# A change to a kernel

A Trainium2 kernel in raw Bass. Each change is traced through the code before it is run; then its result is given, and at the end why.

## The inputs

The reference program's inputs, by name, type and shape:

~~~text
L0_attn_x: float32 [8, 512, 128]
L0_attn_wavelengths: float32 [128]
L0_attn_phase_bias: float32 [128]
L0_attn_Wq: float32 [128, 128]
L0_attn_bq: float32 [128]
L0_attn_Wk: float32 [128, 128]
L0_attn_bk: float32 [128]
L0_attn_Wv: float32 [128, 128]
L0_attn_bv: float32 [128]
L0_attn_Wo: float32 [128, 128]
L0_attn_bo: float32 [128]
L0_ffn_gate_w: float32 [8, 128]
L0_ffn_expert_w: float32 [8, 128, 128]
L1_attn_W_in: float32 [128, 512]
L1_attn_K_conv: float32 [4, 1, 256]
L1_attn_b_conv: float32 [256]
L1_attn_W_x: float32 [128, 96]
L1_attn_W_dt: float32 [64, 256]
L1_attn_b_dt: float32 [256]
L1_attn_A_log: float32 [256, 16]
L1_attn_D: float32 [256]
L1_attn_W_out: float32 [256, 128]
L1_attn_b_out: float32 [128]
L1_ffn_sim_matrix: float32 [128, 16]
L1_ffn_gates: float32 [16]
L1_ffn_q_proj: float32 [16, 128, 64]
L1_ffn_k_proj: float32 [16, 128, 64]
L1_ffn_v_proj: float32 [16, 128, 64]
L1_ffn_o_proj: float32 [16, 64, 128]
~~~

## The kernel

This version passes the check below. Parts that the changes do not touch are left out, as marked.

~~~python
from contextlib import ExitStack
import math
import numpy as np
import concourse.bass as bass
from concourse import mybir
F32 = mybir.dt.float32
BF16 = mybir.dt.bfloat16
ALU = mybir.AluOpType
ACT = mybir.ActivationFunctionType
AX = mybir.AxisListType.X
P = 128
NB = 8
L = 512
NT = L // P
E1 = 8
E2 = 16
HD = 64
NS = 16
DI = 256
NH = DI // P
DR = 64
W3 = 96
EPS = 1e-5
TINY = 1e-24
LOW = -3.0e38
ROUND = 1.5 * 2.0 ** 23
TURN = float(np.nextafter(np.float32(2 * math.pi), np.float32(0)))
HEAD = 64
RING = 4
LINKS_FFN, LINKS_ATT, LINKS_MIX, LINKS_SCAN = 26, 12, 40, 22
def seen(count):
    return count + HEAD
PAIRS = E2 // 2
def experts_at(r, b):
    base = 2 * NB * E1 + r * NB * (E2 + PAIRS)
    return base if isinstance(b, int) and b == 0 else b * (E2 + PAIRS) + (base - PAIRS)
def pairs_at(r, b):
    after = experts_at(r, b + 1) + E2
    return after - E2 if isinstance(b, int) and b == NB - 1 else after
def step(steps, slot, at):
    if slot in at:
        next(steps, None)
def finish(steps):
    for _ in steps:
        pass
def overlapped(eng, front, main, chain=None, links=0):
    finish(front(0, 0))
    with eng.Fori(0, NB // 2 - 1) as i:
        if chain:
            chain.enter(i, 2 * links)
        for par in range(2):
            main(2 * i + par, par, front(2 * i + (par + 1), 1 - par))
        if chain:
            chain.leave(NB // 2 - 1, 2 * links)
    main(NB - 2, 0, front(NB - 1, 1))
    main(NB - 1, 1, iter(()))
def overlapped3(eng, front, experts, back, chain=None, links=0):
    finish(front(0, 0))
    experts(0, 0, iter(()), front(1, 1))
    with eng.Fori(0, NB // 2 - 1) as i:
        if chain:
            chain.enter(i, 2 * links)
        for k in range(2):
            par = (k + 1) % 2
            experts(2 * i + (k + 1), par, back(2 * i + k, 1 - par), front(2 * i + (k + 2), 1 - par))
        if chain:
            chain.leave(NB // 2 - 1, 2 * links)
    experts(NB - 1, 1, back(NB - 2, 0), iter(()))
    finish(back(NB - 1, 1))
class Chain:
    def __init__(self, eng, sem):
        self.eng, self.sem, self.before, self.inside, self.done = eng, sem, 0, 0, 0
    def link(self, instruction):
        instruction.then_inc(self.sem, 1)
        self.done += 1
        self.eng.wait_ge(self.sem, self.before + self.inside + self.done)
    def enter(self, i, links):
        self.before, self.done = self.before + self.done, 0
        self.inside = i * links
    def leave(self, times, links):
        assert self.done == links, (self.done, links)
        self.before, self.inside, self.done = self.before + times * links, 0, 0
def macaron(nc, x, wl, phase, WqT, bq, WkT, bk, Wv, bv, WoT, bo, gateT, expT, W_in, K_conv, b_conv, W_x,
            W_dt, b_dt, A_log, D, W_out, b_out, sim, gates, wqkv, wo2, out):
    with ExitStack() as ctx:
        def sb(name, shape, dt=F32):
            return ctx.enter_context(nc.sbuf_tensor(name, shape, dt))
        progress = []
        def sem(name):
            s = ctx.enter_context(nc.semaphore(name))
            progress.append(s)
            return s
        def plain(name):
            return ctx.enter_context(nc.semaphore(name))
# ... lines 95 to 116 left out
        sig = sb("sig", [P, E2])
        wqkv_sb = sb("wqkv_sb", [P, E2, 3 * HD])
        wo2_sb = sb("wo2_sb", [P, E2 // 2, P])
        win_sb = sb("win_sb", [P, 2 * DI])
        wx_sb = sb("wx_sb", [P, DR + 2 * NS])
        wdt_sb = sb("wdt_sb", [DR, DI])
        wout_sb = sb("wout_sb", [P, NH, P])
        kc = sb("kc", [P, NH, 4])
        bcv = sb("bcv", [P, NH])
        bdt = sb("bdt", [P, NH])
        dhalf = sb("dhalf", [P, NH])
        A = sb("A", [P, NH, NS])
        bout_row = sb("bout_row", [P, P])
        stats = sb("stats", [P, NT * 6])
        mv = sb("mv", [P, NT, 2])
        ve = sb("ve", [P, NT])
        rstd = sb("rstd", [P, NT])
        nsq = sb("nsq", [P, NT])
        invn = sb("invn", [P, NT])
        xn = sb("xn", [P, NT, P])
        xnT = [sb(f"xnT{i}", [P, L]) for i in range(2)]
        lg, eq, pos, oh1, oh2, wts, rem = (sb(n, [P, NT, E2]) for n in ("lg", "eq", "pos", "oh1", "oh2", "wts", "rem"))
        m1, m2, p1, den, anyon = (sb(n, [P, NT]) for n in ("m1", "m2", "p1", "den", "anyon"))
        ex = sb("ex", [P, NT, E2])
        w3 = sb("w3", [P, NT, W3], BF16)
        wT3 = [sb(f"wT3{i}", [W3, L], BF16) for i in range(2)]
        xe = [sb(f"xe{i}", [P, L]) for i in range(RING)]
        both = sb("both", [P, 16, L])
        trn = [both[:, i, :] for i in range(2)]
        whole = [both[:, 2 + i, :] for i in range(2)]
        frac = both[:, 4:8, :]
        feat = both[:, 8:12, :]
        PT = both[:, 12:16, :]
        vext = sb("vext", [P, NT, P + 2])
        rden = sb("rden", [P, NT])
        qk_sb = sb("qk_sb", [P, NT, P])
        v2 = sb("v2", [P, NT, 2, HD])
        qT = sb("qT", [HD, L])
        kT = sb("kT", [HD, L])
        smax = sb("smax", [P, NT])
        nmax = sb("nmax", [P, NT])
        dens = sb("dens", [P, NT])
        prob = [sb(f"prob{i}", [P, L]) for i in range(2)]
        prT = [sb(f"prT{i}", [P, L]) for i in range(2)]
        at2 = sb("at2", [P, L])
        upad = sb("upad", [P, NH, L + 4])
        cv = sb("cv", [P, NH, L])
        th = sb("th", [P, NH, L])
        u2 = [sb(f"u2{i}", [P, NH, L]) for i in range(2)]
        thr = sb("thr", [P, NH, L])
        g2 = [sb(f"g2{i}", [P, NH, L]) for i in range(2)]
        dlt = sb("dlt", [DR, L])
        az = sb("az", [P, NH, L])
        ez = sb("ez", [P, NH, L])
        lz = sb("lz", [P, NH, L])
        dt_ = [sb(f"dt{i}", [P, NH, L]) for i in range(2)]
        du = [sb(f"du{i}", [P, NH, L]) for i in range(2)]
        bc_f = sb("bc_f", [P, NT, 32])
        bc_r = sb("bc_r", [P, NT, 32])
        bc3 = sb("bc3", [P, NT, W3], BF16)
        bcT3 = [sb(f"bcT3{i}", [W3, L], BF16) for i in range(2)]
        Bs = [sb(f"Bs{i}", [P, L]) for i in range(2)]
        dA = [both[:, i, :] for i in range(RING)]
        dB = [both[:, RING + i, :] for i in range(RING)]
        hs = [sb(f"hs{i}", [P, L]) for i in range(RING)]
        hc = [both[:, 2 * RING + i, :] for i in range(RING)]
        yt = both[:, 12:14, :]
        yg = both[:, 14:16, :]
        xb = xe[0]
        bank = [ctx.enter_context(nc.psum_tensor(f"bank{i}", [P, L], F32)) for i in range(8)]
        x_in = plain("x_in")
        w_in = plain("w_in")
        set_pool, set_dve, set_pe, set_act = (plain(n) for n in ("set_pool", "set_dve", "set_pe", "set_act"))
        chain_dve = plain("chain_dve")
        chain_pool = plain("chain_pool")
        layer_done = plain("layer_done")
        stored = plain("stored")
        ln_var = sem("ln_var")
        ln_rstd = sem("ln_rstd")
        xn_made = sem("xn_made")
        xT_ps = sem("xT_ps")
        xT_sb = sem("xT_sb")
        nsq_made = sem("nsq_made")
        invn_made = sem("invn_made")
        lg_ps = sem("lg_ps")
        w3_made = sem("w3_made")
        wT_ps = sem("wT_ps")
        wT_sb = sem("wT_sb")
        bc_ps = sem("bc_ps")
        xe_made = sem("xe_made")
        xe_used = sem("xe_used")
        acc_ps = sem("acc_ps")
        acc_used = sem("acc_used")
        ex_in = sem("ex_in")
        ex_out = sem("ex_out")
        qk_ps, turn_used, frac_made, feat_made, v_ps, v_made, s_ps, p_made = (
            sem(n) for n in ("qk_ps", "turn_used", "frac_made", "feat_made", "v_ps", "v_made", "s_ps", "p_made"))
        qkv_sb, qkT_ps, qkT_sb, sc_ps, nmax_made, prob_made, pT_ps, pT_sb, at_ps, at_sb = (
            sem(n) for n in ("qkv_sb", "qkT_ps", "qkT_sb", "sc_ps", "nmax_made", "prob_made", "pT_ps", "pT_sb", "at_ps", "at_sb"))
        pj_ps, pj_used, u_sb, conv_made, th_made, thr_made, gates_made, ln_made, delta_made, bc_rows_ps, bc3_made, \
            bcT_ps, bcT_sb, B_ps, B_sb, C_ps, dA_made, dB_made, h_made, hc_made, hc_used, yg_made, cv_free, dlt_sb, ez_used = (
                sem(n) for n in ("pj_ps", "pj_used", "u_sb", "conv_made", "th_made", "thr_made", "gates_made",
                                 "ln_made", "delta_made", "bc_rows_ps", "bc3_made", "bcT_ps", "bcT_sb", "B_ps", "B_sb",
                                 "C_ps", "dA_made", "dB_made", "h_made", "hc_made", "hc_used", "yg_made", "cv_free",
                                 "dlt_sb", "ez_used"))
        loads = [
            (wq_sb[:], WqT), (wk_sb[:], WkT), (wv_sb[:], Wv), (wo_sb[:], WoT),
            (cols[:, 0:1], wl.unsqueeze(1)), (cols[:, 1:2], phase.unsqueeze(1)), (cols[:, 2:3], bq.unsqueeze(1)),
            (cols[:, 3:4], bk.unsqueeze(1)), (cols[:, 4:5], bv.unsqueeze(1)),
            (bo_row[:], bo.unsqueeze(0).to_broadcast([P, P])),
            (bout_row[:], b_out.unsqueeze(0).to_broadcast([P, P])),
            (sig[:], gates.unsqueeze(0).to_broadcast([P, E2])),
            (gate_sb[:], gateT), (exp_sb[:], expT), (sim_sb[:], sim), (wqkv_sb[:], wqkv), (wo2_sb[:], wo2),
            (win_sb[:], W_in), (wx_sb[:], W_x), (wdt_sb[:], W_dt),
            (wout_sb[:], W_out.rearrange("(h p) c -> p h c", p=P)),
            (kc[:], K_conv),
            (bcv[:], b_conv.rearrange("(h p) -> p h", p=P)), (bdt[:], b_dt.rearrange("(h p) -> p h", p=P)),
            (dhalf[:], D.rearrange("(h p) -> p h", p=P)), (A[:], A_log.rearrange("(h p) n -> p h n", p=P)),
        ]
        LOADED = 16 * len(loads)
        xr = x.rearrange("b (j p) c -> b p j c", p=P)
        outr = out.rearrange("b (j p) c -> b p j c", p=P)
        def tile(b, j):
            return xs[:, bass.ds(b * L + j * P, P)]
        def seq(b):
            return xs[:, bass.ds(b * L, L)]
        def layer_end(eng, k):
            eng.drain().then_inc(layer_done, 1)
            eng.wait_ge(layer_done, 4 * (k + 1))
        block = ctx.enter_context(nc.Block())
        @block.sync
        def _(sp):
            for s in progress:
                sp.sem_inc(s, HEAD)
            with nc.allow_non_contiguous_dma(reason="small vectors, one element to a partition"):
                for b in range(NB):
                    sp.dma_start(xs[:, b * L:(b + 1) * L].rearrange("p (j c) -> p j c", j=NT), xr[b]).then_inc(x_in, 16)
                    if b == 0:
                        for dst, src in loads:
                            sp.dma_start(dst, src).then_inc(w_in, 16)
            for b in range(NB):
                sp.wait_ge(acc_used, seen(5 * NB + b + 1))
                sp.dma_start(outr[b], xs[:, b * L:(b + 1) * L].rearrange("p (j c) -> p j c", j=NT)).then_inc(stored, 16)
            sp.wait_ge(stored, 16 * NB)
        @block.gpsimd
        def _(pool):
            chain = Chain(pool, chain_pool)
            chain.link(pool.memset(ident[:], 0.0))
            pool.affine_select(out=ident[:], in_=ident[:], compare_op=ALU.not_equal, fill=1.0, base=0,
                               pattern=[[-1, P]], channel_multiplier=1).then_inc(set_pool, 1)
            pool.memset(ones[:], 1.0).then_inc(set_pool, 1)
            pool.memset(half_neg[:], -0.5).then_inc(set_pool, 1)
            chain.link(pool.memset(causal[:], 0.0))
            pool.affine_select(out=causal[:], in_=causal[:], compare_op=ALU.is_ge, fill=LOW, base=0,
                               pattern=[[-1, P]], channel_multiplier=1).then_inc(set_pool, 1)
            chain.link(pool.memset(pick32[:], 0.0))
            for part in range(3):
                chain.link(pool.affine_select(out=pick32[:], in_=pick32[:], compare_op=ALU.not_equal, fill=1.0,
                                              base=-32 * part, pattern=[[-1, 32]], channel_multiplier=1))
            pool.iota(rev[:], pattern=[[0, NT], [-1, E2]], base=E2, channel_multiplier=0,
                      allow_small_or_imprecise_dtypes=True).then_inc(set_pool, 1)
            for m in (upad[:, :, 0:1], upad[:, :, L + 1:L + 4], w3[:], bc3[:]):
                chain.link(pool.memset(m, 0.0))
            pool.memset(vext[:, :, P:P + 2], 1.0).then_inc(set_pool, 1)
            pool.wait_ge(set_dve, 3)
            pool.wait_ge(set_pool, 6)
            pool.tensor_tensor(simn[:], simq[:], half_neg[:], ALU.pow).then_inc(set_pool, 1)
            layer_end(pool, 0)
            def rstd_of(g):
                pool.wait_ge(ln_var, seen(g + 1))
                pool.tensor_tensor(rstd[:], ve[:], half_neg[:, 0:NT], ALU.pow).then_inc(ln_rstd, 1)
            def invn_of(n):
                pool.wait_ge(nsq_made, seen(n + 1))
                pool.tensor_tensor(invn[:], nsq[:], half_neg[:, 0:NT], ALU.pow).then_inc(invn_made, 1)
            def norms(layer):
                with pool.Fori(0, NB) as b:
                    rstd_of(layer * NB + b)
                    if layer in (3, 5):
                        invn_of((layer // 4) * NB + b)
            def scan(layer):
                def front(b, par):
                    rstd_of(layer * NB + b)
                    yield
                def main(b, par, ahead):
                    pool.wait_ge(gates_made, seen(NH * (b + 1)))
                    for s in range(NS):
                        pool.wait_ge(B_sb, seen(b * NS + s + 1))
                        for h in range(NH):
                            k = NH * s + h
                            pool.wait_ge(h_made, seen(b * NS * NH + k + 1 - RING))
                            pool.tensor_tensor(dB[k % RING], du[par][:, h, :], Bs[s % 2][:], ALU.mult).then_inc(dB_made, 1)
                        step(ahead, s, (0,))
                overlapped(pool, front, main)
            for layer in range(6):
                if layer == 4:
                    scan(layer)
                else:
                    norms(layer)
                layer_end(pool, layer + 1)
        @block.scalar
        def _(act):
            act.wait_ge(w_in, LOADED)
            act.activation(sig[:], sig[:], ACT.Exp, scale=-1.0).then_inc(set_act, 1)
            act.activation(A[:], A[:], ACT.Exp).then_inc(set_act, 1)
            act.wait_ge(set_pe, 1)
            act.activation(wvo[:], bank[0][:, 0:P], ACT.Copy).then_inc(set_act, 1)
            layer_end(act, 0)
            def xT_copy(g, par, reader=None, count=None):
                act.wait_ge(xT_ps, seen(g + 1))
                if reader is not None:
                    act.wait_ge(reader, seen(count))
                act.activation(xnT[par][:], bank[0][:], ACT.Copy).then_inc(xT_sb, 1)
            def wT_copy(n, par, spreads):
                act.wait_ge(wT_ps, seen(n + 1))
                act.wait_ge(bc_ps, seen(spreads))
                act.activation(wT3[par][:], bank[1][0:W3, 0:L // 2].bitcast(BF16), ACT.Copy).then_inc(wT_sb, 1)
            def ffn(layer, r):
                with act.Fori(0, NB // 2) as i:
                    for par in range(2):
                        b = 2 * i + par
                        n = r * NB + b
                        xT_copy(layer * NB + b, par, xe_made, (n - 1) * E1)
                        act.wait_ge(ex_in, seen(n + 1))
                        act.activation(ex[:, :, 0], m2[:], ACT.Exp).then_inc(ex_out, 1)
                        wT_copy(n, par, (n - 1) * E1)
            def attention(layer):
                def front(b, par):
                    xT_copy(layer * NB + b, par, v_ps, b - 1)
                    yield
                    act.wait_ge(s_ps, seen(NT * b))
                    for k in range(4):
                        act.wait_ge(frac_made, seen(4 * b + k + 1))
                        act.activation(feat[:, k, :], frac[:, k, :], ACT.Sin, scale=TURN).then_inc(feat_made, 1)
                    yield
                def main(b, par, ahead):
                    act.wait_ge(acc_ps, seen(b))
                    for k in range(NT):
                        act.wait_ge(s_ps, seen(NT * b + k + 1))
                        act.activation(PT[:, k, :], bank[2 + k % 2][:], ACT.Exp, scale=1.0 / math.sqrt(P)).then_inc(p_made, 1)
                        step(ahead, k, (0,))
                    finish(ahead)
                overlapped(act, front, main)
            def routed(layer, r):
                def front(b, par):
                    n = r * NB + b
                    if isinstance(b, int) and b < 2:
                        xT_copy(layer * NB + b, par)
                    else:
                        xT_copy(layer * NB + b, par, xe_made, experts_at(r, b - 1) + 1)
                    act.wait_ge(ex_in, seen(2 * NB + n + 1))
                    act.activation(ex[:], lg[:], ACT.Exp).then_inc(ex_out, 1)
                    yield
                    wT_copy(2 * NB + n, par, experts_at(r, 0) if isinstance(b, int) and b < 2 else pairs_at(r, b - 2) + PAIRS)
                    yield
                def back(b, par):
                    n = r * NB + b
                    act.wait_ge(qkT_ps, seen(n + 1))
                    act.activation(qT[:], bank[0][0:HD, :], ACT.Copy).then_inc(qkT_sb, 1)
                    act.activation(kT[:], bank[0][HD:P, :], ACT.Copy).then_inc(qkT_sb, 1)
                    for t in range(NT):
                        w = (t + 1) * P
                        act.wait_ge(nmax_made, seen(NT * n + t + 1))
                        act.wait_ge(pT_ps, seen(NT * n + t - 1))
                        act.activation(prob[t % 2][:, 0:w], bank[6][:, 0:w], ACT.Exp, bias=nmax[:, t:t + 1],
                                       scale=HD ** -0.5, accum_out=dens[:, t:t + 1]).then_inc(prob_made, 1)
                        act.wait_ge(pT_ps, seen(NT * n + t + 1))
                        act.wait_ge(at_ps, seen(NT * n + t - 1))
                        act.activation(prT[t % 2][:, 0:w], bank[0][:, 0:w], ACT.Copy).then_inc(pT_sb, 1)
                    act.wait_ge(at_ps, seen(NT * (n + 1)))
                    act.activation(at2[:], bank[7][:], ACT.Copy).then_inc(at_sb, 1)
                    yield
                def experts(b, par, behind, ahead):
                    finish(behind)
                    next(ahead, None)
                    act.wait_ge(xe_used, seen(experts_at(r, b) + E2))
                    for h in range(2):
                        qkv = bank[4 + h][:, 0:2 * 3 * HD].rearrange("p (j c) -> p j c", j=2)
                        act.activation(qk_sb[:, 2 * h:2 * h + 2, :], qkv[:, :, 0:P], ACT.Copy).then_inc(qkv_sb, 1)
                        for d in range(2):
                            act.activation(v2[:, 2 * h:2 * h + 2, d, :], qkv[:, :, P:3 * HD], ACT.Copy).then_inc(qkv_sb, 1)
                    finish(ahead)
                overlapped3(act, front, experts, back)
            def scan(layer):
                def front(b, par):
                    xT_copy(layer * NB + b, par, pj_ps, 7 * (b - 2) + 5)
                    yield
                    U = 7 * b
                    for h in range(NH):
                        act.wait_ge(pj_ps, seen(U + h + 1))
                        act.wait_ge(conv_made, seen(NH * b - 1 + h))
                        act.activation(upad[:, h, 1:L + 1], bank[7][:], ACT.Copy).then_inc(pj_used, 1)
                        yield
                    act.wait_ge(gates_made, seen(NH * b))
                    for h in range(NH):
                        act.wait_ge(pj_ps, seen(U + 2 + h + 1))
                        act.activation(thr[:, h, :], bank[7][:], ACT.Tanh, scale=0.5).then_inc(thr_made, 1)
                        yield
                    for h in range(NH):
                        act.wait_ge(conv_made, seen(NH * b + h + 1))
                        act.activation(th[:, h, :], cv[:, h, :], ACT.Tanh, scale=0.5).then_inc(th_made, 1)
                        if h == 0:
                            yield
                            act.wait_ge(pj_ps, seen(U + 5))
                            act.activation(dlt[:], bank[7][0:DR, :], ACT.Copy).then_inc(pj_used, 1)
                        yield
                    act.wait_ge(bcT_ps, seen(b + 1))
                    act.activation(bcT3[par][:], bank[1][0:W3, 0:L // 2].bitcast(BF16), ACT.Copy).then_inc(bcT_sb, 1)
                    yield
                    for h in range(NH):
                        act.wait_ge(pj_ps, seen(U + 5 + h + 1))
                        act.activation(az[:, h, :], bank[7][:], ACT.Abs, bias=bdt[:, h:h + 1]).then_inc(ez_used, 1)
                        act.wait_ge(ez_used, seen(4 * b + 2 * h + 1))
                        act.activation(ez[:, h, :], az[:, h, :], ACT.Exp, scale=-1.0).then_inc(ez_used, 1)
                        yield
                    act.wait_ge(ez_used, seen(4 * b + 4))
                    for h in range(NH):
                        act.activation(lz[:, h, :], ez[:, h, :], ACT.Ln, bias=1.0).then_inc(ln_made, 1)
                    yield
                def main(b, par, ahead):
                    act.wait_ge(gates_made, seen(NH * (b + 1)))
                    for s in range(NS):
                        act.wait_ge(B_ps, seen(b * NS + s + 1))
                        act.wait_ge(dB_made, seen(NH * (b * NS + s - 1)))
                        act.activation(Bs[s % 2][:], bank[2][:], ACT.Copy).then_inc(B_sb, 1)
                        for h in range(NH):
                            k = NH * s + h
                            act.wait_ge(h_made, seen(b * NS * NH + k + 1 - RING))
                            act.activation(dA[k % RING], dt_[par][:, h, :], ACT.Exp, scale=A[:, h, s:s + 1]).then_inc(dA_made, 1)
                        step(ahead, s, (2, 3, 4, 5, 7, 8, 9, 10, 11, 12, 13, 14))
                    finish(ahead)
                overlapped(act, front, main)
            for layer, work in enumerate((lambda: ffn(0, 0), lambda: attention(1), lambda: ffn(2, 1),
                                          lambda: routed(3, 0), lambda: scan(4), lambda: routed(5, 1))):
                work()
                layer_end(act, layer + 1)
        @block.tensor
        def _(pe):
            pe.wait_ge(w_in, LOADED)
            pe.matmul(bank[0][:, 0:P], wv_sb[:], wo_sb[:], start=True, stop=True).then_inc(set_pe, 1)
            pe.wait_ge(set_dve, 2)
            pe.matmul(bank[1][:, 0:P], bv_wide[:], wo_sb[:], start=True, stop=True).then_inc(set_pe, 1)
            pe.wait_ge(set_pool, 2)
            pe.matmul(bank[2][:, 0:E2], ones[:], simq[:], start=True, stop=True).then_inc(set_pe, 1)
            layer_end(pe, 0)
            def xT(g):
                pe.wait_ge(xT_sb, seen(g))
                for j in range(NT):
                    pe.wait_ge(xn_made, seen(NT * g + j + 1))
                    m = pe.transpose(bank[0][:, j * P:(j + 1) * P], xn[:, j, :], ident[:])
                m.then_inc(xT_ps, 1)
            def logits(g, n, par, w, e):
                pe.wait_ge(xT_sb, seen(g + 1))
                pe.wait_ge(wT_sb, seen(n))
                for j in range(NT):
                    m = pe.matmul(bank[1][:, j * e:(j + 1) * e], xnT[par][:, j * P:(j + 1) * P], w[:, 0:e], start=True, stop=True)
                m.then_inc(lg_ps, 1)
            def transpose3(parts, ready, count, done):
                pe.wait_ge(ready, count)
                rows = bank[1][0:W3, 0:L // 2].bitcast(BF16)
                for j in range(NT):
                    m = pe.transpose(rows[:, j * P:(j + 1) * P], parts[:, j, :], identb[:])
                m.then_inc(done, 1)
            def experts(first, count, spread3, weight, banks, width, selector, beside):
                def bc(e):
                    pe.wait_ge(xe_made, seen(first + e - 1))
                    pe.matmul(bank[2 + e % 2][:], selector(e), spread3[:], start=True, stop=True).then_inc(bc_ps, 1)
                per = NT // len(banks)
                bc(0)
                for e in range(count):
                    if e + 1 < count:
                        bc(e + 1)
                    pe.wait_ge(xe_made, seen(first + e + 1))
                    for j in range(NT):
                        m = pe.matmul(banks[j // per][:, (j % per) * width:(j % per + 1) * width],
                                      xe[e % RING][:, j * P:(j + 1) * P], weight[:, e, :],
                                      start=(e == 0 and j % per == 0), stop=(e == count - 1 and j % per == per - 1))
                    m.then_inc(xe_used, 1)
                    beside(e)
            def routing(g, n, par, w, e):
                xT(g)
                yield
                logits(g, n, par, w, e)
                yield
                transpose3(w3, w3_made, seen(n + 1), wT_ps)
                yield
            def ffn(layer, r):
                def front(b, par):
                    return routing(layer * NB + b, r * NB + b, par, gate_sb, E1)
                def main(b, par, ahead):
                    n = r * NB + b
                    pe.wait_ge(wT_sb, seen(n + 1))
                    pe.wait_ge(acc_used, seen(layer * NB + b - 1))
                    experts(n * E1, E1, wT3[par], exp_sb, [bank[7 - par]], P, lambda e: pick[:, e, :],
                            lambda e: step(ahead, e, (2, 4)))
                    finish(ahead)
                overlapped(pe, front, main)
# ... lines 513 to 527 left out
                def main(b, par, ahead):
                    for k in range(NT):
                        pe.wait_ge(feat_made, seen(4 * b + 4))
                        pe.wait_ge(p_made, seen(NT * b + k - 1))
                        for c in range(2):
                            m = pe.matmul(bank[2 + k % 2][:], feat[:, 2 + c, k * P:(k + 1) * P], feat[:, c, :],
                                          start=(c == 0), stop=(c == 1))
                        m.then_inc(s_ps, 1)
                        step(ahead, k, (0, 1))
                    pe.wait_ge(acc_used, seen(layer * NB + b))
                    pe.wait_ge(v_made, seen(b + 1))
                    for k in range(NT):
                        pe.wait_ge(p_made, seen(NT * b + k + 1))
                        for j in range(NT):
                            m = pe.matmul(bank[(7, 1)[j // 2]][:, (j % 2) * (P + 2):(j % 2 + 1) * (P + 2)],
                                          PT[:, k, j * P:(j + 1) * P], vext[:, k, :],
                                          start=(k == 0 and j % 2 == 0), stop=(k == NT - 1 and j % 2 == 1))
                    m.then_inc(acc_ps, 1)
                    finish(ahead)
                overlapped(pe, front, main)
            def routed(layer, r):
                def front(b, par):
                    n = r * NB + b
                    if not (isinstance(b, int) and b < 2):
                        pe.wait_ge(pT_sb, seen(NT * (n - 1)))
                    yield from routing(layer * NB + b, 2 * NB + n, par, simn, E2)
                def back(b, par):
# ... lines 555 to 562 left out
                    def scores(t):
                        pe.wait_ge(prob_made, seen(NT * n + t))
                        s = bank[6]
                        q = qT[:, t * P:(t + 1) * P]
                        pe.matmul(s[:, t * P:(t + 1) * P], q, kT[:, t * P:(t + 1) * P], start=True, stop=False)
                        m = pe.matmul(s[:, t * P:(t + 1) * P], identb[:], causal[:], start=False, stop=True)
                        if t:
                            m = pe.matmul(s[:, 0:t * P], q, kT[:, 0:t * P], start=True, stop=True)
                        m.then_inc(sc_ps, 1)
# ... lines 572 to 574 left out
                    for t in range(NT):
                        pe.wait_ge(prob_made, seen(NT * n + t + 1))
                        pe.wait_ge(pT_sb, seen(NT * n + t))
                        for k in range(t + 1):
                            m = pe.transpose(bank[0][:, k * P:(k + 1) * P], prob[t % 2][:, k * P:(k + 1) * P], ident[:])
                        m.then_inc(pT_ps, 1)
                        if t + 1 < NT:
                            scores(t + 1)
                        yield
                        if t == 0:
                            pe.wait_ge(acc_used, seen(g))
                        pe.wait_ge(pT_sb, seen(NT * n + t + 1))
                        for k in range(t + 1):
                            m = pe.matmul(bank[7][:, t * P:(t + 1) * P], v2[:, k, :, :].rearrange("p a c -> p (a c)"),
                                          prT[t % 2][:, k * P:(k + 1) * P], start=(k == 0), stop=(k == t))
                        m.then_inc(at_ps, 1)
                        yield
                def pairs(b, par, beside):
                    pe.wait_ge(at_sb, seen(r * NB + b + 1))
                    experts(pairs_at(r, b), PAIRS, wT3[par], wo2_sb, [bank[7]], P,
                            lambda e: pick2[:, e, :, :].rearrange("p a c -> p (a c)"), beside)
                def middle(b, par, behind, ahead):
                    pe.wait_ge(wT_sb, seen(2 * NB + r * NB + b + 1))
                    pe.wait_ge(qkv_sb, seen(6 * (r * NB + b)))
                    def beside(e):
                        step(behind, e, range(0, 13))
                        step(ahead, e, (13, 15))
                    experts(experts_at(r, b), E2, wT3[par], wqkv_sb, [bank[4], bank[5]], 3 * HD, lambda e: pick[:, e, :], beside)
                    if not (isinstance(b, int) and b == 0):
                        pairs(b - 1, 1 - par, lambda e: step(ahead, e, (6,)))
                    finish(ahead)
                def last(b, par):
                    yield from back(b, par)
                    if isinstance(b, int) and b == NB - 1:
                        pairs(b, par, lambda e: None)
                overlapped3(pe, front, middle, last)
            def scan(layer):
                def front(b, par):
                    g = layer * NB + b
                    U = 7 * b
                    xT(g)
                    yield
                    pe.wait_ge(xT_sb, seen(g + 1))
                    pe.wait_ge(bcT_sb, seen(b))
                    for j in range(NT):
                        m = pe.matmul(bank[1][:, j * 32:(j + 1) * 32], xnT[par][:, j * P:(j + 1) * P], wx_sb[:, DR:DR + 32], start=True, stop=True)
                    m.then_inc(bc_rows_ps, 1)
                    pe.wait_ge(acc_used, seen(g - 1))
                    for k in range(2 * NH):
                        if k:
                            pe.wait_ge(pj_used, seen(U + k))
                        pe.matmul(bank[7][:], win_sb[:, k * P:(k + 1) * P], xnT[par][:], start=True, stop=True).then_inc(pj_ps, 1)
                        yield
                    pe.wait_ge(pj_used, seen(U + 4))
                    pe.matmul(bank[7][0:DR, :], wx_sb[:, 0:DR], xnT[par][:], start=True, stop=True).then_inc(pj_ps, 1)
                    yield
                    transpose3(bc3, bc3_made, seen(b + 1), bcT_ps)
                    yield
                    for h in range(NH):
                        pe.wait_ge(pj_used, seen(U + 5 + h))
                        pe.matmul(bank[7][:], wdt_sb[:, h * P:(h + 1) * P], dlt[:], start=True, stop=True).then_inc(pj_ps, 1)
                        yield
                def main(b, par, ahead):
                    pe.wait_ge(bcT_sb, seen(b + 1))
                    def spread(s):
                        pe.wait_ge(B_sb, seen(b * NS + s))
                        pe.matmul(bank[2][:], pick[:, s, :], bcT3[par][:], start=True, stop=True).then_inc(B_ps, 1)
                        pe.wait_ge(hc_made, seen(NH * (b * NS + s - 1)))
                        pe.matmul(bank[(3, 6)[s % 2]][:], pick[:, NS + s, :], bcT3[par][:], start=True, stop=True).then_inc(C_ps, 1)
                    spread(0)
                    for s in range(NS):
                        if s + 1 < NS:
                            spread(s + 1)
                        for h in range(NH):
                            k = NH * s + h
                            pe.wait_ge(hc_made, seen(b * NS * NH + k + 1))
                            if s == 0:
                                pe.wait_ge(yg_made, seen(NH * b))
                            pe.matmul(bank[4 + h][:], ident[:], hc[k % RING], start=(s == 0), stop=(s == NS - 1)).then_inc(hc_used, 1)
                        step(ahead, s, (1, 2, 3, 4, 6, 8, 9, 10, 12))
                    finish(ahead)
                    pe.wait_ge(pj_used, seen(7 * (b + 1) if isinstance(b, int) and b == NB - 1 else 7 * (b + 2)))
                    pe.wait_ge(yg_made, seen(NH * (b + 1)))
                    for j in range(NT):
                        for h in range(NH):
                            m = pe.matmul(bank[7][:, j * P:(j + 1) * P], yg[:, h, j * P:(j + 1) * P], wout_sb[:, h, :],
                                          start=(h == 0), stop=(h == NH - 1))
                    m.then_inc(acc_ps, 1)
                overlapped(pe, front, main)
            for layer, work in enumerate((lambda: ffn(0, 0), lambda: attention(1), lambda: ffn(2, 1),
                                          lambda: routed(3, 0), lambda: scan(4), lambda: routed(5, 1))):
                work()
                layer_end(pe, layer + 1)
        @block.vector
        def _(dve):
            chain = Chain(dve, chain_dve)
            link = chain.link
            def over(v, e):
                return v.unsqueeze(2).to_broadcast([P, NT, e])
            dve.wait_ge(w_in, LOADED)
            dve.tensor_tensor(simq[:], sim_sb[:], sim_sb[:], ALU.mult).then_inc(set_dve, 1)
            dve.tensor_copy(bv_wide[:], cols[:, 4:5].to_broadcast([P, P])).then_inc(set_dve, 1)
            link(dve.tensor_scalar(turn[:, 0:1], cols[:, 0:1], 1e-8, None, ALU.add))
            link(dve.reciprocal(turn[:, 0:1], turn[:, 0:1]))
            link(dve.tensor_scalar(turn[:, 0:1], turn[:, 0:1], 1.0 / (2 * math.pi), None, ALU.mult))
            link(dve.tensor_scalar(turn[:, 3:4], cols[:, 1:2], 1.0 / (2 * math.pi), None, ALU.mult))
            for k in range(2):
                link(dve.scalar_tensor_tensor(turn[:, 1 + k:2 + k], cols[:, 2 + k:3 + k], turn[:, 0:1], turn[:, 3:4], ALU.mult, ALU.add))
            link(dve.tensor_scalar(dhalf[:], dhalf[:], 0.5, None, ALU.mult))
            dve.wait_ge(set_act, 2)
            link(dve.tensor_scalar(sig[:], sig[:], 1.0, None, ALU.add))
            link(dve.reciprocal(sig[:], sig[:]))
            link(dve.tensor_scalar(A[:], A[:], -1.0, None, ALU.mult))
            dve.wait_ge(set_pe, 3)
            link(dve.tensor_tensor(brow[:], bank[1][:, 0:P], bo_row[:], ALU.add))
            dve.tensor_scalar(simq[:], bank[2][:, 0:E2], TINY, None, ALU.max).then_inc(set_dve, 1)
            dve.wait_ge(set_pool, 6)
            link(dve.tensor_copy(identb[:], ident[:]))
            link(dve.tensor_copy(pick[:], pick32[:].unsqueeze(2).to_broadcast([W3, 32, P])))
            link(dve.tensor_copy(pick2[:].rearrange("k e a c -> k (e a) c"), pick32[:, 0:E2].unsqueeze(2).to_broadcast([W3, E2, HD])))
            dve.wait_ge(set_pool, 7)
            link(dve.tensor_tensor(simn[:], simn[:], sim_sb[:], ALU.mult))
            layer_end(dve, 0)
            dve.wait_ge(x_in, 16 * NB)
            def norm(g, b):
                for j in range(NT):
                    last = dve.bn_stats(stats[:, 6 * j:6 * j + 6], tile(b, j))
                link(last)
                st = stats[:].rearrange("p (j k) -> p j k", k=6)
                dve.tensor_tensor(mv[:, :, 0], st[:, :, 1], st[:, :, 4], ALU.add)
                dve.tensor_tensor(mv[:, :, 1], st[:, :, 2], st[:, :, 5], ALU.add)
                link(dve.tensor_tensor(ve[:], st[:, :, 1], st[:, :, 4], ALU.subtract))
                dve.tensor_scalar(mv[:, :, 0], mv[:, :, 0], 0.5, None, ALU.mult)
                link(dve.scalar_tensor_tensor(ve[:], ve[:], 0.25, ve[:], ALU.mult, ALU.mult))
# ... lines 709 to 716 left out
            def argmax(v, top, onehot, e):
                link(dve.tensor_reduce(top, v, AX, ALU.max))
                link(dve.tensor_tensor(eq[:, :, 0:e], v, over(top, e), ALU.is_equal))
                link(dve.tensor_tensor(pos[:, :, 0:e], eq[:, :, 0:e], rev[:, :, 0:e], ALU.mult))
                link(dve.tensor_reduce(p1[:], pos[:, :, 0:e], AX, ALU.max))
                link(dve.tensor_tensor(onehot, rev[:, :, 0:e], over(p1[:], e), ALU.is_equal))
            def top_two(e):
                argmax(lg[:, :, 0:e], m1[:], oh1[:, :, 0:e], e)
                link(dve.scalar_tensor_tensor(rem[:, :, 0:e], oh1[:, :, 0:e], LOW, lg[:, :, 0:e], ALU.mult, ALU.add))
                argmax(rem[:, :, 0:e], m2[:], oh2[:, :, 0:e], e)
            def three_parts(v, r, parts, e, done):
                link(dve.tensor_copy(parts[:, :, 0:e], v))
                link(dve.tensor_tensor(r, v, parts[:, :, 0:e], ALU.subtract))
                link(dve.tensor_copy(parts[:, :, 32:32 + e], r))
                link(dve.tensor_tensor(r, r, parts[:, :, 32:32 + e], ALU.subtract))
                dve.tensor_copy(parts[:, :, 64:64 + e], r).then_inc(done, 1)
            def scale_tiles(first, count, what, beside):
                for e in range(count):
                    dve.wait_ge(bc_ps, seen(first + e + 1))
                    dve.wait_ge(xe_used, seen(first + e + 1 - RING))
                    dve.tensor_tensor(xe[e % RING][:], what, bank[2 + e % 2][:], ALU.mult).then_inc(xe_made, 1)
                    beside(e)
            def ffn(layer, r):
# ... lines 740 to 757 left out
                def main(b, par, ahead):
                    n = r * NB + b
                    dve.wait_ge(xT_sb, seen(layer * NB + b + 1))
                    scale_tiles(n * E1, E1, xnT[par][:], lambda e: step(ahead, e, (0, 1, 5, 6)))
                    finish(ahead)
                    dve.wait_ge(xe_used, seen((n + 1) * E1))
                    dve.scalar_tensor_tensor(seq(b), bank[7 - par][:], 0.5, seq(b), ALU.mult, ALU.add).then_inc(acc_used, 1)
# ... lines 765 to 784 left out
                def main(b, par, ahead):
                    for _ in range(3):
                        next(ahead, None)
                    dve.wait_ge(acc_ps, seen(b + 1))
                    for h in range(2):
                        pv = bank[(7, 1)[h]][:, 0:2 * (P + 2)].rearrange("p (j c) -> p j c", j=2)
                        link(dve.reciprocal(rden[:, 2 * h:2 * h + 2], pv[:, :, P]))
                    for j in range(NT):
                        o = (j % 2) * (P + 2)
                        m = dve.scalar_tensor_tensor(tile(b, j), bank[(7, 1)[j // 2]][:, o:o + P], rden[:, j:j + 1], tile(b, j), ALU.mult, ALU.add)
                    m.then_inc(acc_used, 1)
                    finish(ahead)
# ... lines 797 to 826 left out
                def back(b, par):
                    n = r * NB + b
                    for t in range(NT):
                        dve.wait_ge(sc_ps, seen(NT * n + t + 1))
                        link(dve.tensor_reduce(smax[:, t:t + 1], bank[6][:, 0:(t + 1) * P], AX, ALU.max))
                        dve.tensor_scalar(nmax[:, t:t + 1], smax[:, t:t + 1], -HD ** -0.5, None, ALU.mult).then_inc(nmax_made, 1)
                        yield
                    if isinstance(b, int) and b == NB - 1:
                        pairs(b, lambda e: None)
                def pairs(b, beside):
                    n = r * NB + b
                    first = pairs_at(r, b)
                    dve.wait_ge(at_sb, seen(n + 1))
                    scale_tiles(first, PAIRS, at2[:], beside)
                    link(dve.tensor_scalar(rden[:], dens[:], 2.0, None, ALU.mult))
                    link(dve.reciprocal(rden[:], rden[:]))
                    dve.wait_ge(xe_used, seen(first + PAIRS))
                    for j in range(NT):
                        m = dve.scalar_tensor_tensor(tile(b, j), bank[7][:, j * P:(j + 1) * P], rden[:, j:j + 1], tile(b, j), ALU.mult, ALU.add)
                    m.then_inc(acc_used, 1)
                def middle(b, par, behind, ahead):
                    def beside(e):
                        step(behind, e, (2, 4, 6, 8))
                        step(ahead, e, (10, 11))
                    dve.wait_ge(xT_sb, seen(layer * NB + b + 1))
                    scale_tiles(experts_at(r, b), E2, xnT[par][:], beside)
                    next(ahead, None)
                    if not (isinstance(b, int) and b == 0):
                        pairs(b - 1, lambda e: step(ahead, e, (2,)))
                    finish(ahead)
                overlapped3(dve, front, middle, back, chain, LINKS_MIX)
            def scan(layer):
                def front(b, par):
                    U = 7 * b
# ... lines 861 to 887 left out
                    for h in range(NH):
                        dve.wait_ge(pj_used, seen(U + 6 + h))
                        dve.wait_ge(ln_made, seen(NH * b + h + 1))
                        link(dve.tensor_tensor(dt_[par][:, h, :], dt_[par][:, h, :], lz[:, h, :], ALU.add))
                        dve.scalar_tensor_tensor(du[par][:, h, :], dt_[par][:, h, :], 0.5, u2[par][:, h, :], ALU.mult, ALU.mult).then_inc(gates_made, 1)
                        yield
                def main(b, par, ahead):
                    K = b * NS * NH
                    def times_C(k):
                        dve.wait_ge(h_made, seen(K + k + 1))
                        dve.wait_ge(C_ps, seen(b * NS + k // NH + 1))
                        dve.wait_ge(hc_used, seen(K + k + 1 - RING))
                        dve.tensor_tensor(hc[k % RING], hs[k % RING][:], bank[(3, 6)[(k // NH) % 2]][:], ALU.mult).then_inc(hc_made, 1)
                    for k in range(NS * NH):
                        dve.wait_ge(dA_made, seen(K + k + 1))
                        dve.wait_ge(dB_made, seen(K + k + 1))
                        dve.wait_ge(hc_made, seen(K + k + 1 - RING))
                        dve.tensor_tensor_scan(hs[k % RING][:], dA[k % RING], dB[k % RING], 0.0, ALU.mult, ALU.add).then_inc(h_made, 1)
                        if k:
                            times_C(k - 1)
                        step(ahead, k, (0, 2, 7, 8, 10, 12, 15, 18, 22, 26, 29, 30, 31))
                    times_C(NS * NH - 1)
                    dve.wait_ge(hc_used, seen(K + NS * NH))
                    for h in range(NH):
                        link(dve.scalar_tensor_tensor(yt[:, h, :], u2[par][:, h, :], dhalf[:, h:h + 1], bank[4 + h][:], ALU.mult, ALU.add))
                    for h in range(NH):
                        dve.scalar_tensor_tensor(yg[:, h, :], yt[:, h, :], 0.5, g2[par][:, h, :], ALU.mult, ALU.mult).then_inc(yg_made, 1)
                    finish(ahead)
                    dve.wait_ge(acc_ps, seen(NB + b + 1))
                    link(dve.tensor_tensor(xb[:].rearrange("p (j c) -> p j c", j=NT), bank[7][:].rearrange("p (j c) -> p j c", j=NT),
                                           bout_row[:].unsqueeze(1).to_broadcast([P, NT, P]), ALU.add))
                    dve.tensor_tensor(seq(b), seq(b), xb[:], ALU.add).then_inc(acc_used, 1)
# ... lines 920 to 924 left out
def kernel(**inputs):
# ... lines 926 to 944 left out
    for name, v in laid.items():
        v = _np.ascontiguousarray(v)
        arrays[f"in_{name}_dram"] = v
        args.append(nc.dram_tensor(f"in_{name}_dram", v.shape, _mybir.dt.from_np(v.dtype), kind="ExternalInput").ap())
    args.append(nc.dram_tensor("out_0_dram", (8, 512, 128), _mybir.dt.float32, kind="ExternalOutput").ap())
# ... lines 950 to 953 left out
~~~

## The check

Each version is built for the chip and then run in the instruction-level simulator with its race detector on. The run must end, and the outputs must be finite and agree with the reference within bounds. A version can fail by a data race, a semaphore race, a deadlock, NaN or inf, wrong values, a read of memory that it has not written, or a refusal by the build. The simulator fills memory that was never written with NaN and refuses most reads of bytes that still belong to an earlier tile.

## Change 1, to the kernel above

~~~diff
--- before.py
+++ after.py
@@ -26,6 +26,7 @@
 ROUND = 1.5 * 2.0 ** 23
 TURN = float(np.nextafter(np.float32(2 * math.pi), np.float32(0)))
 HEAD = 64
+LEAD = 2
 RING = 4
 LINKS_FFN, LINKS_ATT, LINKS_MIX, LINKS_SCAN = 26, 12, 40, 22
 def seen(count):
@@ -175,7 +176,7 @@
         bc_r = sb("bc_r", [P, NT, 32])
         bc3 = sb("bc3", [P, NT, W3], BF16)
         bcT3 = [sb(f"bcT3{i}", [W3, L], BF16) for i in range(2)]
-        Bs = [sb(f"Bs{i}", [P, L]) for i in range(2)]
+        Bs = prob + prT
         dA = [both[:, i, :] for i in range(RING)]
         dB = [both[:, RING + i, :] for i in range(RING)]
         hs = [sb(f"hs{i}", [P, L]) for i in range(RING)]
@@ -304,7 +305,7 @@
                         for h in range(NH):
                             k = NH * s + h
                             pool.wait_ge(h_made, seen(b * NS * NH + k + 1 - RING))
-                            pool.tensor_tensor(dB[k % RING], du[par][:, h, :], Bs[s % 2][:], ALU.mult).then_inc(dB_made, 1)
+                            pool.tensor_tensor(dB[k % RING], du[par][:, h, :], Bs[s % RING][:], ALU.mult).then_inc(dB_made, 1)
                         step(ahead, s, (0,))
                 overlapped(pool, front, main)
             for layer in range(6):
@@ -433,15 +434,20 @@
                         act.activation(lz[:, h, :], ez[:, h, :], ACT.Ln, bias=1.0).then_inc(ln_made, 1)
                     yield
                 def main(b, par, ahead):
+                    def copy_B(s):
+                        act.wait_ge(B_ps, seen(b * NS + s + 1))
+                        act.wait_ge(dB_made, seen(NH * (b * NS + s + 1 - RING)))
+                        act.activation(Bs[s % RING][:], bank[2][:], ACT.Copy).then_inc(B_sb, 1)
+                    for s in range(LEAD):
+                        copy_B(s)
                     act.wait_ge(gates_made, seen(NH * (b + 1)))
                     for s in range(NS):
-                        act.wait_ge(B_ps, seen(b * NS + s + 1))
-                        act.wait_ge(dB_made, seen(NH * (b * NS + s - 1)))
-                        act.activation(Bs[s % 2][:], bank[2][:], ACT.Copy).then_inc(B_sb, 1)
                         for h in range(NH):
                             k = NH * s + h
                             act.wait_ge(h_made, seen(b * NS * NH + k + 1 - RING))
                             act.activation(dA[k % RING], dt_[par][:, h, :], ACT.Exp, scale=A[:, h, s:s + 1]).then_inc(dA_made, 1)
+                        if s + LEAD < NS:
+                            copy_B(s + LEAD)
                         step(ahead, s, (2, 3, 4, 5, 7, 8, 9, 10, 11, 12, 13, 14))
                     finish(ahead)
                 overlapped(act, front, main)
@@ -636,15 +642,20 @@
                         yield
                 def main(b, par, ahead):
                     pe.wait_ge(bcT_sb, seen(b + 1))
-                    def spread(s):
+                    def spread_B(s):
                         pe.wait_ge(B_sb, seen(b * NS + s))
                         pe.matmul(bank[2][:], pick[:, s, :], bcT3[par][:], start=True, stop=True).then_inc(B_ps, 1)
+                    def spread_C(s):
                         pe.wait_ge(hc_made, seen(NH * (b * NS + s - 1)))
                         pe.matmul(bank[(3, 6)[s % 2]][:], pick[:, NS + s, :], bcT3[par][:], start=True, stop=True).then_inc(C_ps, 1)
-                    spread(0)
+                    for s in range(LEAD):
+                        spread_B(s)
+                    spread_C(0)
                     for s in range(NS):
+                        if s + LEAD < NS:
+                            spread_B(s + LEAD)
                         if s + 1 < NS:
-                            spread(s + 1)
+                            spread_C(s + 1)
                         for h in range(NH):
                             k = NH * s + h
                             pe.wait_ge(hc_made, seen(b * NS * NH + k + 1))
~~~

### Trace

1. The hunks in order:
 - Constant `LEAD = 2` is added.
 - `Bs` goes from two own buffers to `prob + prT`, four `[P, L]` F32 buffers.
 - Pool's `dB` product reads `Bs[s % RING]`.
 - ACT `main` in `scan` gets `copy_B`, with two copies before the `gates_made` wait and `copy_B(s + LEAD)` after the two `dA` of each trip. It touches bank 2, `Bs`, `B_ps`, `dB_made`, `B_sb`.
 - PE `main` splits `spread` into `spread_B` (bank 2, `B_ps`) and `spread_C` (banks 3 and 6, `C_ps`), with B two ahead and C one ahead.

2. Names and shapes. `prob` and `prT` are made above the `Bs` line, each a list of two `[P, L]` F32 tensors, so the sum has four entries and `s % RING` is 0..3. SBUF use falls by 4 KiB. ACT reads PSUM and writes SBUF; Pool reads only SBUF. The operands stay legal.

3. Does the alias let `Bs` meet attention data? In the printed code ACT writes `prob`/`prT` and PE reads them in `routed` `back`, layers 3 and 5 only. Between layers each of four engines does `eng.drain().then_inc(layer_done, 1)` and waits `4 * (k + 1)`. The Trainium skill's PSUM page says a drain waits for the engine to go fully idle. PE's last read of layer 3 precedes ACT's first copy of layer 4, and Pool's last read precedes layer 5's first `prob` write. Layer 5 rewrites what it reads: `prob[t % 2][:, 0:w]` is written before the transposes of k ≤ t. The alias closes at `layer_end`.

4. Slot reuse of `Bs`. `copy_B(s)` waits `dB_made` for `NH * (b*NS + s + 1 - 4)`.
 - b=0, s=0: 64 - 6 = 58, met by the single `sem_inc` of 64; nothing was in the slot.
 - b=0, s=4: 64 + 2, so both products of s=0 are done; slot 0 is free.
 - b=1, s=0: 64 + 26, the products of s=0..12; s=12 was slot 0's last user.
 - b=7, s=15: 64 + 2*124, the products through s=11 of that sequence, slot 3.
 Apart from that `sem_inc`, only Pool increments `dB_made`. Pool reads after `B_sb` ≥ `b*NS + s + 1`, which is the copy of s. The counts are exact.

5. Bank 2. `spread_B(s)` waits `B_sb` ≥ `b*NS + s`, the copy of s-1; `copy_B(s)` waits `B_ps` ≥ `b*NS + s + 1`. Spread and copy alternate strictly: spread 0, copy 0, spread 1, copy 1. At b=1, s=0 the wait is 16, the last copy of b=0. One bank suffices in spite of LEAD 2, and no collision or overwrite is possible. `start=True` on each spread means nothing accumulates.

6. Banks 3 and 6. `spread_C(s)` keeps its wait `hc_made` ≥ `NH*(b*NS+s-1)`, both reads of s-2, the earlier user of that bank. Trip s still issues C(s+1) before its accumulations. DVE needs `C_ps` for k // 2, still one ahead.

7. `bcT3[par]` in the prologue. PE waits `bcT_sb` for b+1 first. ACT writes the other parity during main(b). Its rewrite of this parity waits for a transpose that PE issues in main(b+1), after the spreads of main(b); PE matmuls complete in program order per the Trainium skill's TensorE page. This closes.

8. Prologue deadlock? ACT now waits `B_ps` before `gates_made`. PE reaches main(b) after main(b-1)'s tail, which waits `pj_used` 7*(b+1) and `yg_made` NH*b. Those come from front(b) and from DVE's main(b-1), which needs the `dA` that ACT issued in main(b-1), Pool's `dB`, and the `C_ps` and `hc_used` of PE matmuls issued before that tail. ACT finished front(b) there too. Copy 1 needs spread 1, which needs copy 0. For b=0, front(0) is complete on every engine. No cycle.

9. Steady loop. PE trip s issues B(s+2) after `B_sb` = s+2, that is copy s+1, issued in ACT's trip s-1 after its `dA`. ACT trip s issues copy s+2, needing PE to have begun trip s, hence `hc_made` up to k=2s-1. At s=0 this is immediate. At s=7, copy 9 needs hc 13, which DVE makes after scan 14, whose `dA` precedes copy 9 in ACT's trip 7. At s=13, copy 15 needs hc 25, made after scan 26; dA 26 is already issued. Trips 14 and 15 copy nothing. The bare pipeline is free of cycles.

10. Do the `ahead` steps make one? ACT step s now waits until PE begins trip s; before, trip s-1 sufficed. A PE step s that needs ACT step s+1 would hang. PE steps at 1, 2, 3, 4, 6, 8, 9, 10, 12 are: xT; rows plus k=0; k=1; k=2; k=3; dlt projection; transpose; dt 0; dt 1. Their direct ACT needs are: step 2 needs the xT copy (ACT 2), 3 needs upad 0 (ACT 3), 4 needs upad 1 (ACT 4), and 10 needs dlt (ACT 9). None needs a later ACT step.

11. DVE as the third party. ACT step s now needs times_C(2s-1), issued after scan 2s, so all DVE steps at k ≤ 2s-1. Where ACT step s already needed PE step s-1 (3, 4, 5, 7, 9, 13), PE step s-1 demanded at least those DVE steps, so nothing tightens. New pressure falls on ACT 8 (th 0, DVE steps ≤ 15), ACT 10 (th 1, ≤ 19) and ACT 12 (az/ez 0, ≤ 23). Would a DVE step at k=15 wait for th 0, or one at 18 for th 1?

12. DVE's front is partly left out, so its waits cannot be quoted. Printed waits bound it. DVE's gate product of half 1 needs thr 1 (ACT 7), hence k ≥ 14; PE step 8 needs that bank read, and with PE held there DVE can reach k=19. PE step 12 needs the first dt read, reachable only up to k=27, so that sits at 26 or earlier. If the products follow ACT's own order, one step each, gate 1, u 0 and u 1 fall at 15, 18 and 22, then dt at 26 and 29, and the printed `ln_made` segments at 30 and 31. That gives 18 > 15, 22 > 19 and 26 > 23. This rests on the assumed order, but the thirteen steps fit it.

13. While PE is held in step s, DVE's reach is not reduced. ACT does `dA` of trip s+1 before blocking on copy s+3, so scans run to 2s+3. Before, copy s+2 blocked trip s+2, giving the same 2s+3. For s=6, DVE still reaches k=15.

14. Weighing. Counts, bank alternation, alias and buffer lifetime all close. The riskiest new access is the early copy into the shared `prob`/`prT` slots, closed by `act.wait_ge(dB_made, seen(NH * (b * NS + s + 1 - RING)))` and by `layer_end`. The residual risk is a hang through unseen DVE front waits, and the bounds make it small. The forecast is that the version passes.

Verdict before the run: it passes the check (chance of passing: 88 in 100).

### Result

The version passed the check.

## Why change 1 passed

A near version deadlocked:

~~~text
DeadlockException: Deadlock detected!
simulate(): machine quiescent with 5 timeline(s) still parked — deadlock:
  Core 0: ACT waits for PE, PE waits for DVE, DVE waits for ACT.
  The program has branches, so an instruction said to be still to come may never run.
  Core 0: ACT is stuck at I-1422 (RegisterAlu, just before kernel.py:440): B_ps (Sem159) is 67 and must be >= 68. PE I-5033 (Matmult, kernel.py:647) adds 1 on each pass of its loop, and PE is stuck in that loop at I-5068; 63 more instructions would add to it.
[cut]
~~~

From that version to this one:

~~~diff
--- before.py
+++ after.py
@@ -443,10 +443,10 @@
                     act.wait_ge(gates_made, seen(NH * (b + 1)))
                     for s in range(NS):
-                        if s + LEAD < NS:
-                            copy_B(s + LEAD)
                         for h in range(NH):
                             k = NH * s + h
                             act.wait_ge(h_made, seen(b * NS * NH + k + 1 - RING))
                             act.activation(dA[k % RING], dt_[par][:, h, :], ACT.Exp, scale=A[:, h, s:s + 1]).then_inc(dA_made, 1)
+                        if s + LEAD < NS:
+                            copy_B(s + LEAD)
                         step(ahead, s, (2, 3, 4, 5, 7, 8, 9, 10, 11, 12, 13, 14))
                     finish(ahead)
~~~

The place most open to breaking is where `copy_B(s + LEAD)` stands relative to the two `dA` activations of trip s. PE issues `spread_B(s + 2)` only at the head of its trip s, after trip s-1 has waited for hc 2s-1. DVE makes that hc in `times_C(2s-1)`, issued after scan 2s, and scan 2s waits for dA 2s. ACT must therefore issue dA 2s before it waits for spread s+2. The passing version does: `copy_B(s + LEAD)` follows the `for h` loop.

The near version copied first, and its message fits trip 1 of b=0. `B_ps` is 67, that is 64 + 3, so spreads 0, 1 and 2 were issued, and ACT waits for 68 in `copy_B(3)`. Spread 3 belongs to PE trip 1, and trip 0 must first see hc 1. DVE issues `times_C(1)` after scan 2, which needs dA 2, and in that version dA 2 stood behind `copy_B(3)` on ACT. That is the printed ring: ACT for PE, PE for DVE, DVE for ACT. That I-5068 is PE's trip 0 accumulation for k=1 is likely; the message does not name that wait.

The deciding rule comes from the code's waits and in-order issue, and the message confirms it. The ring has the same order of waits on a chip; not run.

The trace in hindsight. The forecast was right. Step 9 decided it: copy s+2 needs hc 2s-1, made after scan 2s, whose dA ACT has already issued. Its samples recount correctly: copy 9 needs hc 13 and scan 14, and copy 15 needs hc 25 and scan 26. The general sentences in steps 10 and 11, that ACT step s now waits for PE to begin trip s and so needs `times_C(2s-1)`, are false for ACT step 14: trip 14 copies nothing, as step 9 says, so that step needs PE only to have begun trip 13, as before, and DVE steps only up to k=25. Step 11's lists also leave out ACT step 2, which already needed PE step 1, and ACT step 11, which now needs PE steps up to 10 and DVE steps up to k=21. On the printed lines all of this is harmless, while any wait in DVE's hidden part stays unseen. Step 12 rested on DVE front lines left out and on a guessed order of them. The pass settles that these unseen waits cause no hang in the simulator, but does not confirm the order.

To carry over. When a copy is moved ahead in a software pipeline, check that the engine first issues everything the producer of that copy's input must see finished, following the ring through every engine for trips 0 and 1.
